# A change to a kernel

A Trainium2 kernel in Tile for eight cores. Each change is traced through the code before it is run; then its result is given, and at the end why.

## The inputs

From the reference program:

~~~python
kernel_name = 'mk_adaln_d1_jaxref_r8_2bd802'
~~~

The reference program's inputs, by name, type and shape, before any split over the cores:

~~~text
L0_attn_x: bfloat16 [8, 512, 128]
L0_attn_Wqkv: bfloat16 [384, 128]
L0_attn_bqkv: bfloat16 [384]
L0_attn_Wout: bfloat16 [128, 128]
L0_attn_bout: bfloat16 [128]
L0_attn_gamma: bfloat16 [128]
L0_attn_beta: bfloat16 [128]
L0_ffn_ln1_w: bfloat16 [128]
L0_ffn_ln1_b: bfloat16 [128]
L0_ffn_w_qkv: bfloat16 [128, 384]
L0_ffn_w_proj: bfloat16 [128, 128]
L0_ffn_ln2_w: bfloat16 [128]
L0_ffn_ln2_b: bfloat16 [128]
L0_ffn_gate_w: bfloat16 [128, 8]
L0_ffn_gate_b: bfloat16 [8]
L0_ffn_w1: bfloat16 [8, 128, 512]
L0_ffn_w2: bfloat16 [8, 512, 128]
L0_c: bfloat16 [8, 128]
L0_wmod: bfloat16 [128, 768]
~~~

## The kernel

This version passes the check below. Lines that stand in the diff are not repeated here, as marked.

~~~python
import numpy as np
import concourse.bass as bass
import concourse.tile as tile
from concourse import mybir
F32 = mybir.dt.float32
BF = mybir.dt.bfloat16
FH = mybir.dt.float16
U32 = mybir.dt.uint32
A = mybir.AluOpType
AF = mybir.ActivationFunctionType
PSUM = bass.MemoryType.PSUM
P = 128
NT = 4
# ... lines 14 to 48 stand in the diff
        wk = st.enter_context(tc.tile_pool(name="wk", bufs=3))
# ... lines 50 to 159 stand in the diff
        hT = cp.tile([P, NT, P], FH, name="hT")
        qk = cp.tile([P, NT, 2, P], FH, name="qk")
        vones = cp.tile([P, NT, H, 9], FH, name="vones")
        nc.gpsimd.memset(vones[:, :, :, 8:9], 1.0)
        v2 = cp.tile([P, NT, H, 9], FH, name="v2")
        nc.gpsimd.memset(v2[:, :, :, 8:9], 1.0)
# ... lines 166 to 189 stand in the diff
            nc.vector.tensor_scalar(out=rr[:], in0=qkp[:, 0:2, :], scalar1=0.0, scalar2=1e-4, op0=A.max, op1=A.add)
# ... lines 191 to 221 stand in the diff
            ao = wk.tile([P, H, HE], FH, name="ao")
            nc.vector.tensor_tensor(out=ao[:], in0=av[:, :, 0:8], in1=den[:, :, None].to_broadcast([P, H, HE]), op=A.mult)
            aT_p = mtile([P, P], FH)
            nc.tensor.transpose(aT_p[:], ao[:].rearrange("p h f -> p (h f)"), ident)
# ... lines 226 to 233 stand in the diff
            nc.vector.scalar_tensor_tensor(out=x1[:, i, :], in0=t1[:], scalar=rs, in1=xb[:, i, :], op0=A.mult, op1=A.add)
            mu, rs = ln_stats(x1[:, i, :])
# ... lines 236 to 248 stand in the diff
            nc.tensor.matmul(qp[:, 2, :], xnT[:], w2qkv[:, 2 * P:3 * P], start=False, stop=True)
            if i == 0:
                ksum = wk.tile([P, 1], F32, name="ksum")
                nc.vector.tensor_reduce(out=ksum[:], in_=qp[:, 1, :], axis=mybir.AxisListType.X, op=A.add)
# ... lines 253 to 260 stand in the diff
            for half in range(2):
                sps = sp.tile([P, 2, 4, P], F32, name="s")
                for j in range(4):
# ... lines 264 to 271 stand in the diff
                    nc.tensor.matmul(acc[:, h, :], pt[:, i, kt, h, :], v2[:, kt, h, :], start=(kt == 0 and h == 0), stop=(kt == NT - 1 and h == H - 1))
            den = wk.tile([P, H], F32, name="den")
            nc.vector.reciprocal(out=den[:], in_=acc[:, :, 8])
            ao = wk.tile([P, H, HE], FH, name="ao")
            nc.vector.tensor_tensor(out=ao[:], in0=acc[:, :, 0:8], in1=den[:, :, None].to_broadcast([P, H, HE]), op=A.mult)
            aT_p = mtile([P, P], FH)
# ... lines 278 to 299 stand in the diff
            nc.vector.max(out=mx[:], in_=lgs[:])
            ix = wk.tile([P, 8], U32, name="ix")
            nc.vector.max_index(out=ix[:], in_max=mx[:], in_values=lgs[:])
# ... lines 303 to 311 stand in the diff
                nc.tensor.matmul(xmp[:], xn[:], dg[:, 4 * hf:4 * hf + 4, :], start=True, stop=True)
                if hf == 0:
                    nc.vector.tensor_copy(out=xm[:, 0:4, :], in_=xmp[:])
# ... lines 315 to 354 stand in the diff
~~~

## The check

Each version is built for the chip and then run in the instruction-level simulator with its race detector on. The run must end, and the outputs must be finite and agree with the reference within bounds. A version can fail by a data race, a semaphore race, a deadlock, NaN or inf, wrong values, a read of memory that it has not written, or a refusal by the build. The simulator fills memory that was never written with NaN and refuses most reads of bytes that still belong to an earlier tile. Tile gives a tile its slot at its first write; tiles of one tag take their slots in the order in which the code first writes them, while other ready work may be reordered; a deadlock over slots is found when the kernel is built.

## Change 1, to the kernel above

~~~diff
--- before.py
+++ after.py
@@ -14,35 +14,34 @@
 H = 16
 HE = 8
 NE = 8
-SHIFT = 56.0
-ROWS = ["bq", "bk", "bv", "bout", "gamma", "beta", "ln1w", "ln1b", "ln2w", "ln2b", "c", "gate_b"]
-RI = {n: i for i, n in enumerate(ROWS)}
-NR = len(ROWS)
+ROWS_A = ["bq", "bk", "bv", "bout", "gamma", "beta"]
+ROWS_B = ["ln2w", "ln2b", "gate_b"]
+RI = {n: i for rows in (ROWS_A, ROWS_B) for i, n in enumerate(rows)}
+NR = len(ROWS_A)
+SHIFT = 72.0
 def input_shard_spec():
     ax = ("core_a", "core_b", "hbm")
     return {"L0_attn_x": (ax, None, None), "L0_c": (ax, None)}
 def _consts():
     ident = np.eye(P, dtype=np.float32)
-    causal = np.triu(np.ones((P, P), np.float32))
+    causal = np.triu(np.ones((64, 64), np.float32))
+    causal = np.concatenate([causal, causal], axis=0)
     m16 = (np.arange(P)[:, None] // HE == np.arange(H)[None, :]).astype(np.float32)
-    hm = m16.reshape(P, 4, 4).sum(1)
+    hm = np.repeat(m16.reshape(P, 4, 4).sum(1), P, axis=1)
     bd = np.repeat(m16, HE + 1, axis=1)
     code = np.concatenate([ident * (e + 1) - 1 for e in range(NE)], axis=1)
     iota8 = np.tile(np.arange(NE, dtype=np.float32), (P, 1))
-    sel = np.zeros((P, NR, P), np.float32)
+    sel = np.zeros((NR, NR, P), np.float32)
     for r in range(NR):
         sel[r, r] = 1
-    a = np.concatenate([ident, sel.reshape(P, -1)], axis=1).astype(np.float16)
-    b = np.concatenate([causal, hm, bd, iota8, code], axis=1).astype(np.float16)
-    return a, b
+    f = lambda *t: np.concatenate(t, axis=1).astype(np.float16)
+    return f(ident), f(sel.reshape(NR, -1)), f(causal, hm, bd), f(iota8, code)
 def kernel(tc, ins, outs):
     nc = tc.nc
     out = outs[0]
     I = {k[3:]: v for k, v in ins.items()}
     x, c = I["attn_x"], I["c"]
-    ca_np, cb_np = _consts()
-    ca_t = nc.inline_tensor(ca_np, name="ca_tab")
-    cb_t = nc.inline_tensor(cb_np, name="cb_tab")
+    tabs = [nc.inline_tensor(t, name=n) for t, n in zip(_consts(), ("t_id", "t_sel", "t_mask", "t_code"))]
     from contextlib import ExitStack
     with ExitStack() as st:
         cp = st.enter_context(tc.tile_pool(name="cp", bufs=1))
@@ -50,110 +49,119 @@
         sp = st.enter_context(tc.tile_pool(name="sp", bufs=2, space=PSUM))
         ap = st.enter_context(tc.tile_pool(name="ap", bufs=2, space=PSUM))
         mp = st.enter_context(tc.tile_pool(name="mp", bufs=2, space=PSUM))
-        xt = cp.tile([P, NT, P], BF, name="xt")
-        nc.sync.dma_start(out=xt[:], in_=x[0].rearrange("(t p) d -> p t d", p=P))
-        vec = cp.tile([NR, P], BF, name="vec")
-        nc.gpsimd.memset(vec[:], 0.0)
-        ca = cp.tile([P, P + NR * P], FH, name="ca")
-        nc.scalar.dma_start(out=ca[:], in_=ca_t[:])
-        nc.sync.dma_start(out=vec[RI["c"]:RI["c"] + 1, :], in_=c[:])
-        wq_n = cp.tile([P, 3, P], BF, name="wq_n")
-        nc.scalar.dma_start(out=wq_n[:], in_=I["attn_Wqkv"].rearrange("(j p) d -> p j d", p=P))
-        nc.sync.dma_start(out=vec[0:3, :], in_=I["attn_bqkv"][:].rearrange("(r d) -> r d", r=3))
-        wmod = cp.tile([P, 6 * P], BF, name="wmod")
-        nc.sync.dma_start(out=wmod[:], in_=I["wmod"][:])
-        for nm, key in (("bout", "attn_bout"), ("gamma", "attn_gamma"), ("beta", "attn_beta"),
-                        ("ln1w", "ffn_ln1_w"), ("ln1b", "ffn_ln1_b"), ("ln2w", "ffn_ln2_w"), ("ln2b", "ffn_ln2_b")):
-            nc.gpsimd.dma_start(out=vec[RI[nm]:RI[nm] + 1, :], in_=I[key][:].rearrange("(r d) -> r d", r=1))
-        nc.gpsimd.dma_start(out=vec[RI["gate_b"]:RI["gate_b"] + 1, 0:NE], in_=I["ffn_gate_b"][:].rearrange("(r d) -> r d", r=1))
-        wo_n = cp.tile([P, P], BF, name="wo_n")
-        nc.scalar.dma_start(out=wo_n[:], in_=I["attn_Wout"][:])
-        cb = cp.tile([P, cb_np.shape[1]], FH, name="cb")
-        nc.scalar.dma_start(out=cb[:], in_=cb_t[:])
-        w2qkv = cp.tile([P, 3 * P], BF, name="w2qkv")
-        nc.sync.dma_start(out=w2qkv[:], in_=I["ffn_w_qkv"][:])
-        wproj = cp.tile([P, P], BF, name="wproj")
-        nc.sync.dma_start(out=wproj[:], in_=I["ffn_w_proj"][:])
-        gw = cp.tile([P, NE], BF, name="gw")
-        nc.sync.dma_start(out=gw[:], in_=I["ffn_gate_w"][:])
-        w1 = cp.tile([P, NE, 512], BF, name="w1")
-        nc.sync.dma_start(out=w1[:], in_=I["ffn_w1"].rearrange("e d h -> d e h"))
+        def load(shape, dt, name, src, eng=nc.sync):
+            t = cp.tile(shape, dt, name=name)
+            eng.dma_start(out=t[:], in_=src)
+            return t
+        def row(v, r=1):
+            return v[:].rearrange("(r d) -> r d", r=r)
+        def col(v):
+            return v.rearrange("(p o) -> p o", o=1)
+        veca = cp.tile([len(ROWS_A), P], BF, name="veca")
+        vecb = cp.tile([len(ROWS_B), P], BF, name="vecb")
+        nc.gpsimd.memset(vecb[:], 0.0)
+        xt = load([P, NT, P], BF, "xt", x[0].rearrange("(t p) d -> p t d", p=P))
+        ident_t = load([P, P], FH, "ident", tabs[0][:], nc.scalar)
+        ccol = load([P, 1], BF, "ccol", col(c[0]), nc.scalar)
+        wq_n = load([P, 3, P], BF, "wq_n", I["attn_Wqkv"].rearrange("(j p) d -> p j d", p=P))
+        wmod = load([P, 6 * P], BF, "wmod", I["wmod"][:], nc.scalar)
+        nc.sync.dma_start(out=veca[0:3, :], in_=row(I["attn_bqkv"], 3))
+        sel_t = load([NR, NR * P], FH, "sel_t", tabs[1][:], nc.scalar)
+        nc.sync.dma_start(out=veca[3:4, :], in_=row(I["attn_bout"]))
+        nc.sync.dma_start(out=veca[4:5, :], in_=row(I["attn_gamma"]))
+        nc.sync.dma_start(out=veca[5:6, :], in_=row(I["attn_beta"]))
+        masks = load([P, P * 4 + 64 + 144], FH, "masks", tabs[2][:])
+        wo_n = load([P, P], BF, "wo_n", I["attn_Wout"][:])
+        lncol = cp.tile([P, 2], BF, name="lncol")
+        nc.sync.dma_start(out=lncol[:, 0:1], in_=col(I["ffn_ln1_w"]))
+        nc.sync.dma_start(out=lncol[:, 1:2], in_=col(I["ffn_ln1_b"]))
+        w2qkv = load([P, 3 * P], BF, "w2qkv", I["ffn_w_qkv"][:])
+        wproj = load([P, P], BF, "wproj", I["ffn_w_proj"][:])
+        nc.sync.dma_start(out=vecb[0:1, :], in_=row(I["ffn_ln2_w"]))
+        nc.sync.dma_start(out=vecb[1:2, :], in_=row(I["ffn_ln2_b"]))
+        nc.sync.dma_start(out=vecb[2:3, 0:NE], in_=row(I["ffn_gate_b"]))
+        gw = load([P, NE], BF, "gw", I["ffn_gate_w"][:])
+        codes = load([P, NE + NE * P], FH, "codes", tabs[3][:])
+        w1 = load([P, NE, 512], BF, "w1", I["ffn_w1"].rearrange("e d h -> d e h"))
         w2 = cp.tile([P, 4, NE, P], BF, name="w2")
         for cc in range(4):
             nc.sync.dma_start(out=w2[:, cc], in_=I["ffn_w2"][:, cc * P:(cc + 1) * P, :].rearrange("e p d -> p e d"))
-        ident = ca[:, 0:P]
+        ident = ident_t[:]
         def sel(r, n=P):
-            return ca[0:NR, P + RI[r] * P:P + RI[r] * P + n]
-        causal = cb[:, 0:P]
-        hm = cb[:, P:P + 4]
-        bd = cb[:, P + 4:P + 4 + 144]
-        iota8 = cb[:, P + 148:P + 156]
-        code = cb[:, P + 156:P + 156 + 1024]
+            k = len(ROWS_A) if r in ROWS_A else len(ROWS_B)
+            return sel_t[0:k, RI[r] * P:RI[r] * P + n]
+        causal = masks[:, 0:64]
+        hmd = masks[:, 64:64 + 512].rearrange("p (j t) -> p j t", j=4)
+        bd = masks[:, 576:576 + 144]
+        iota8 = codes[:, 0:NE]
+        code = codes[:, NE:NE + NE * P]
         identb = cp.tile([P, P], BF, name="identb")
         nc.vector.tensor_copy(out=identb[:], in_=ident)
-        hmf = cp.tile([P, 4], F32, name="hmf")
-        nc.gpsimd.tensor_copy(out=hmf[:], in_=hm)
         nhalf = cp.tile([P, 4], F32, name="nhalf")
         nc.gpsimd.memset(nhalf[:], -0.5)
-        nshift = cp.tile([P, 1], F32, name="nshift")
-        nc.gpsimd.memset(nshift[:], -SHIFT)
         def mtile(shape, dt=F32):
             return mp.tile(shape, dt, name="m")
-        vT = mtile([P, NR], BF)
-        nc.tensor.transpose(vT[:], vec[:], identb[0:NR, 0:NR])
-        vTs = cp.tile([P, NR], F32, name="vTs")
-        nc.vector.tensor_copy(out=vTs[:], in_=vT[:])
         th = cp.tile([P, 1], F32, name="th")
-        nc.scalar.activation(th[:], vTs[:, RI["c"]:RI["c"] + 1], AF.Tanh, scale=0.5)
-        hc = cp.tile([P, 1], F32, name="hc")
-        nc.vector.tensor_scalar(out=hc[:], in0=vTs[:, RI["c"]:RI["c"] + 1], scalar1=0.5, scalar2=None, op0=A.mult)
+        nc.scalar.activation(th[:], ccol[:], AF.Tanh, scale=0.5)
         sc = cp.tile([P, 1], FH, name="sc")
-        nc.vector.scalar_tensor_tensor(out=sc[:], in0=th[:], scalar=1.0, in1=hc[:], op0=A.add, op1=A.mult)
+        nc.vector.scalar_tensor_tensor(out=sc[:], in0=th[:], scalar=1.0, in1=ccol[:], op0=A.add, op1=A.mult)
+        wT_p = mtile([P, 3, P], BF)
+        for j in range(3):
+            nc.tensor.transpose(wT_p[:, j, :], wq_n[:, j, :], identb[:])
+        wT = cp.tile([P, 3, P], BF, name="wT")
+        nc.scalar.copy(wT[:], wT_p[:])
         modT = mtile([P, 2])
         for j in range(2):
             nc.tensor.matmul(modT[:, j:j + 1], wmod[:, j * P:(j + 1) * P], sc[:], start=(j == 0), stop=(j == 1))
         mods = cp.tile([P, 2], F32, name="mods")
-        nc.vector.tensor_copy(out=mods[:, 0:1], in_=modT[:, 0:1])
-        nc.vector.tensor_scalar(out=mods[:, 1:2], in0=modT[:, 1:2], scalar1=1.0, scalar2=None, op0=A.add)
-        wT_p = mtile([P, 4, P], BF)
-        for j in range(3):
-            nc.tensor.transpose(wT_p[:, j, :], wq_n[:, j, :], identb[:])
-        nc.tensor.transpose(wT_p[:, 3, :], wo_n[:], identb[:])
-        wT = cp.tile([P, 4, P], BF, name="wT")
-        nc.scalar.copy(wT[:], wT_p[:])
+        nc.vector.tensor_scalar(out=mods[:, 0:1], in0=modT[:, 0:1], scalar1=0.5, scalar2=None, op0=A.mult)
+        nc.vector.tensor_scalar(out=mods[:, 1:2], in0=modT[:, 1:2], scalar1=0.5, scalar2=1.0, op0=A.mult, op1=A.add)
         scb = cp.tile([P, P], FH, name="scb")
         nc.gpsimd.tensor_copy(out=scb[:], in_=sc[:, 0:1].to_broadcast([P, P]))
-        mb_p = mtile([P, 4, P])
-        nc.tensor.matmul(mb_p[:], scb[:], wmod[:, 2 * P:6 * P], start=True, stop=True)
+        woT = cp.tile([P, P], BF, name="woT")
         mb = cp.tile([P, 4, P], F32, name="mb")
-        nc.scalar.copy(mb[:], mb_p[:])
-        vb_p = mtile([P, 4, P])
-        for k, r in enumerate(("gamma", "beta", "ln2w", "ln2b")):
-            nc.tensor.matmul(vb_p[:, k, :], sel(r), vec[:], start=(k == 0), stop=(k == 3))
-        vb = cp.tile([P, 4, P], F32, name="vb")
-        nc.scalar.copy(vb[:], vb_p[:])
         gg = cp.tile([P, 2, P], F32, name="gg")
         sg = cp.tile([P, 2, P], F32, name="sg")
-        gsrc = mb[:, 0:4:3, :]
-        nc.vector.tensor_scalar(out=sg[:], in0=gsrc, scalar1=0.0, scalar2=2.0, op0=A.is_ge, op1=A.mult)
-        nc.vector.scalar_tensor_tensor(out=gg[:], in0=sg[:], scalar=-1.0, in1=gsrc, op0=A.add, op1=A.mult)
-        nc.vector.tensor_scalar(out=gg[:], in0=gg[:], scalar1=0.25, scalar2=None, op0=A.max)
-        nc.vector.scalar_tensor_tensor(out=gg[:], in0=sg[:], scalar=-1.0, in1=gg[:], op0=A.add, op1=A.mult)
         gam = cp.tile([P, P], F32, name="gam")
-        nc.gpsimd.tensor_tensor(out=gam[:], in0=gg[:, 0, :], in1=vb[:, 0, :], op=A.mult)
         gbe = cp.tile([P, P], F32, name="gbe")
-        nc.gpsimd.tensor_tensor(out=gbe[:], in0=gg[:, 0, :], in1=vb[:, 1, :], op=A.mult)
         cb1 = cp.tile([P, P], F32, name="cb1")
-        nc.gpsimd.tensor_scalar(out=cb1[:], in0=mb[:, 2, :], scalar1=1.0, scalar2=None, op0=A.add)
         xb = cp.tile([P, NT, P], F32, name="xb")
-        nc.gpsimd.tensor_tensor(out=xb[:], in0=xt[:], in1=gbe[:, None, :].to_broadcast([P, NT, P]), op=A.add)
+        vb = cp.tile([P, 2, P], F32, name="vb")
+        def setup2():
+            wo_p = mtile([P, P], BF)
+            nc.tensor.transpose(wo_p[:], wo_n[:], identb[:])
+            nc.scalar.copy(woT[:], wo_p[:])
+            mb_p = mtile([P, 4, P])
+            nc.tensor.matmul(mb_p[:], scb[:], wmod[:, 2 * P:6 * P], start=True, stop=True)
+            nc.scalar.activation(mb[:], mb_p[:], AF.Copy, scale=0.5)
+            gsrc = mb[:, 0:4:3, :]
+            nc.gpsimd.tensor_scalar(out=sg[:], in0=gsrc, scalar1=0.0, scalar2=2.0, op0=A.is_ge, op1=A.mult)
+            nc.gpsimd.tensor_scalar(out=sg[:], in0=sg[:], scalar1=-1.0, scalar2=1.0, op0=A.add, op1=A.mult)
+            nc.gpsimd.tensor_tensor(out=gg[:], in0=sg[:], in1=gsrc, op=A.mult)
+            nc.gpsimd.tensor_scalar(out=gg[:], in0=gg[:], scalar1=0.25, scalar2=None, op0=A.max)
+            nc.gpsimd.tensor_tensor(out=gg[:], in0=sg[:], in1=gg[:], op=A.mult)
+            va = wk.tile([P, 2, P], F32, name="va")
+            va_p = mtile([P, 2, P])
+            for k, r in enumerate(("gamma", "beta")):
+                nc.tensor.matmul(va_p[:, k, :], sel(r), veca[:], start=(k == 0), stop=(k == 1))
+            nc.scalar.copy(va[:], va_p[:])
+            nc.gpsimd.tensor_tensor(out=gam[:], in0=gg[:, 0, :], in1=va[:, 0, :], op=A.mult)
+            nc.gpsimd.tensor_tensor(out=gbe[:], in0=gg[:, 0, :], in1=va[:, 1, :], op=A.mult)
+            for i in range(NT):
+                nc.gpsimd.tensor_tensor(out=xb[:, i, :], in0=xt[:, i, :], in1=gbe[:], op=A.add)
+            nc.gpsimd.tensor_scalar(out=cb1[:], in0=mb[:, 2, :], scalar1=1.0, scalar2=1.0, op0=A.add, op1=A.mult)
+        def setup3():
+            vb_p = mtile([P, 2, P])
+            for k, r in enumerate(("ln2w", "ln2b")):
+                nc.tensor.matmul(vb_p[:, k, :], sel(r), vecb[:], start=(k == 0), stop=(k == 1))
+            nc.scalar.copy(vb[:], vb_p[:])
         def ln_stats(src, eps=1e-5):
             s6 = wk.tile([P, 6], F32, name="s6")
             nc.vector.bn_stats(out=s6[:], in_=src)
             mv = wk.tile([P, 2], F32, name="mv")
             nc.vector.bn_aggr(out=mv[:], in_=s6[:])
             ve = wk.tile([P, 1], F32, name="ve")
-            nc.vector.tensor_scalar(out=ve[:], in0=mv[:, 1:2], scalar1=eps, scalar2=None, op0=A.add)
+            nc.gpsimd.tensor_scalar(out=ve[:], in0=mv[:, 1:2], scalar1=eps, scalar2=None, op0=A.add)
             rs = wk.tile([P, 1], F32, name="rs")
             nc.gpsimd.tensor_tensor(out=rs[:], in0=ve[:], in1=nhalf[:, 0:1], op=A.pow)
             return mv[:, 0:1], rs[:]
@@ -166,24 +174,27 @@
         ktok = cp.tile([P, NT, P], FH, name="ktok")
         x1 = cp.tile([P, NT, P], F32, name="x1")
         h2 = cp.tile([P, NT, P], F32, name="h2")
+        h2h = cp.tile([P, NT, P], FH, name="h2h")
         q2 = cp.tile([P, NT, P], FH, name="q2")
         k2m = cp.tile([P, NT, 4, P], FH, name="k2m")
         kr = cp.tile([P, 4], F32, name="kr")
         pt = cp.tile([P, NT, NT, H, P], BF, name="pt")
         fin = cp.tile([P, NT, P], BF, name="fin")
-        def stage_a(i):
+        def stage_a(i, mid=None):
             mu, rs = ln_stats(xt[:, i, :])
             xh = wk.tile([P, P], FH, name="xh")
             nc.vector.tensor_scalar(out=xh[:], in0=xt[:, i, :], scalar1=mu, scalar2=rs, op0=A.subtract, op1=A.mult)
             xT = mtile([P, P], FH)
             nc.tensor.transpose(xT[:], xh[:], ident)
             nc.vector.tensor_scalar(out=hT[:, i, :], in0=xT[:], scalar1=mods[:, 1:2], scalar2=mods[:, 0:1], op0=A.mult, op1=A.add)
+            if mid:
+                mid()
             qkp = mtile([P, 3, P])
             for j, r in enumerate(("bq", "bk")):
                 nc.tensor.matmul(qkp[:, j, :], wT[:, j, :], hT[:, i, :], start=(j == 0), stop=False)
-                nc.tensor.matmul(qkp[:, j, :], vec[:], sel(r), start=False, stop=False)
+                nc.tensor.matmul(qkp[:, j, :], veca[:], sel(r), start=False, stop=False)
             nc.tensor.matmul(qkp[:, 2, :], hT[:, i, :], wT[:, 2, :], start=False, stop=False)
-            nc.tensor.matmul(qkp[:, 2, :], sel("bv"), vec[:], start=False, stop=True)
+            nc.tensor.matmul(qkp[:, 2, :], sel("bv"), veca[:], start=False, stop=True)
             ee = wk.tile([P, 2, P], F32, name="ee")
             nc.scalar.activation(ee[:], qkp[:, 0:2, :], AF.Exp)
             rr = wk.tile([P, 2, P], F32, name="rr")
@@ -191,31 +202,34 @@
             nc.vector.scalar_tensor_tensor(out=qk[:, i], in0=ee[:], scalar=1.0, in1=rr[:], op0=A.min, op1=A.add)
             nc.scalar.copy(vones[:, i, :, 0:8], qkp[:, 2, :].rearrange("p (h f) -> p h f", h=H))
             km = wk.tile([P, 4, P], FH, name="km")
-            for j in range(4):
-                nc.gpsimd.tensor_scalar(out=km[:, j, :], in0=qk[:, i, 1, :], scalar1=hmf[:, j:j + 1], scalar2=1.0, op0=A.mult, op1=A.mult)
-            if i < NT - 1:
-                kT = mtile([P, P], FH)
-                nc.tensor.transpose(kT[:], qk[:, i, 1, :], ident)
-                nc.scalar.copy(ktok[:, i, :], kT[:])
-            am = wk.tile([P, 4, 4, P], BF, name="am", bufs=2)
-            for half in range(2):
-                sps = sp.tile([P, 2, 4, P], F32, name="s")
+            nc.vector.tensor_tensor(out=km[:], in0=qk[:, i, 1, None, :].to_broadcast([P, 4, P]), in1=hmd, op=A.mult)
+            kT = mtile([P, P], FH)
+            nc.tensor.transpose(kT[:], qk[:, i, 1, :], ident)
+            nc.scalar.copy(ktok[:, i, :], kT[:])
+            am = wk.tile([P, 4, 4, 64], BF, name="am", bufs=2)
+            sps = sp.tile([P, 4, 4, 64], F32, name="s")
+            for s in range(2):
                 for j in range(4):
-                    for g2 in range(2):
-                        g = half * 2 + g2
-                        nc.tensor.matmul(sps[:, g2, j, :], km[32 * g:32 * g + 32, j, :], qk[32 * g:32 * g + 32, i, 0, :], start=True, stop=True)
-                nc.vector.tensor_tensor(out=am[:, 2 * half:2 * half + 2], in0=sps[:],
-                                        in1=causal[:, None, None, :].to_broadcast([P, 2, 4, P]), op=A.mult)
+                    for g in (0, 2, 1, 3):
+                        nc.tensor.matmul(sps[64 * s:64 * s + 64, g, j, :], km[32 * g:32 * g + 32, j, 64 * s:64 * s + 64],
+                                         qk[32 * g:32 * g + 32, i, 0, 64 * s:64 * s + 64], start=True, stop=True)
+            nc.vector.tensor_tensor(out=am[:], in0=sps[:], in1=causal[:, None, None, :].to_broadcast([P, 4, 4, 64]), op=A.mult)
             av = ap.tile([P, H, 9], F32, name="acc")
-            if i > 0:
-                kv = mtile([P, 144])
+            ss = [1] if i == 0 else [0, 1]
+            kv = mtile([P, 2, 144])
+            for s in ss:
                 for t in range(i):
-                    nc.tensor.matmul(kv[:], ktok[:, t, :], vones[:, t].rearrange("p h f -> p (h f)"), start=(t == 0), stop=(t == i - 1))
-                kvs = wk.tile([P, 144], BF, name="kvs")
-                nc.vector.tensor_tensor(out=kvs[:], in0=kv[:], in1=bd, op=A.mult)
-                nc.tensor.matmul(av[:].rearrange("p h f -> p (h f)"), qk[:, i, 0, :], kvs[:], start=True, stop=False)
-            for h in range(H):
-                nc.tensor.matmul(av[:, h, :], am[:, h // 4, h % 4, :], vones[:, i, h, :], start=(i == 0 and h == 0), stop=(h == H - 1))
+                    nc.tensor.matmul(kv[:, s, :], ktok[:, t, :], vones[:, t].rearrange("p h f -> p (h f)"), start=(s == ss[0] and t == 0), stop=False)
+                if s == 1:
+                    nc.tensor.matmul(kv[:, 1, :], ktok[0:64, i, :], vones[0:64, i].rearrange("p h f -> p (h f)"), start=(i == 0), stop=True)
+            kvs = wk.tile([P, 2, 144], BF, name="kvs")
+            nc.vector.tensor_tensor(out=kvs[:, ss[0]:2, :], in0=kv[:, ss[0]:2, :], in1=bd[:, None, :].to_broadcast([P, len(ss), 144]), op=A.mult)
+            for s in range(2):
+                r = slice(64 * s, 64 * s + 64)
+                if s in ss:
+                    nc.tensor.matmul(av[r].rearrange("p h f -> p (h f)"), qk[:, i, 0, r], kvs[:, s, :], start=True, stop=False)
+                for h in range(H):
+                    nc.tensor.matmul(av[r, h, :], am[r, h // 4, h % 4, :], vones[r, i, h, :], start=(s not in ss and h == 0), stop=(h == H - 1))
             den = wk.tile([P, H], F32, name="den")
             nc.vector.tensor_scalar(out=den[:], in0=av[:, :, 8], scalar1=1e-4 * 8 ** 0.5, scalar2=None, op0=A.add)
             nc.vector.reciprocal(out=den[:], in_=den[:])
@@ -226,8 +240,8 @@
             aT = wk.tile([P, P], FH, name="aT")
             nc.vector.tensor_copy(out=aT[:], in_=aT_p[:])
             op = mtile([P, P])
-            nc.tensor.matmul(op[:], aT[:], wT[:, 3, :], start=True, stop=False)
-            nc.tensor.matmul(op[:], sel("bout"), vec[:], start=False, stop=True)
+            nc.tensor.matmul(op[:], aT[:], woT[:], start=True, stop=False)
+            nc.tensor.matmul(op[:], sel("bout"), veca[:], start=False, stop=True)
             mu, rs = ln_stats(op[:])
             t1 = wk.tile([P, P], F32, name="t1")
             nc.vector.scalar_tensor_tensor(out=t1[:], in0=op[:], scalar=mu, in1=gam[:], op0=A.subtract, op1=A.mult)
@@ -236,13 +250,14 @@
             t2 = wk.tile([P, P], F32, name="t2")
             nc.vector.scalar_tensor_tensor(out=t2[:], in0=x1[:, i, :], scalar=mu, in1=cb1[:], op0=A.subtract, op1=A.mult)
             nc.vector.scalar_tensor_tensor(out=h2[:, i, :], in0=t2[:], scalar=rs, in1=mb[:, 1, :], op0=A.mult, op1=A.add)
+            nc.gpsimd.tensor_copy(out=h2h[:, i, :], in_=h2[:, i, :])
             mu, rs = ln_stats(h2[:, i, :])
             hh = wk.tile([P, P], FH, name="hh")
             nc.vector.tensor_scalar(out=hh[:], in0=h2[:, i, :], scalar1=mu, scalar2=rs, op0=A.subtract, op1=A.mult)
             hhT = mtile([P, P], FH)
             nc.tensor.transpose(hhT[:], hh[:], ident)
             xnT = wk.tile([P, P], FH, name="xnT")
-            nc.vector.tensor_scalar(out=xnT[:], in0=hhT[:], scalar1=vTs[:, RI["ln1w"]:RI["ln1w"] + 1], scalar2=vTs[:, RI["ln1b"]:RI["ln1b"] + 1], op0=A.mult, op1=A.add)
+            nc.vector.tensor_scalar(out=xnT[:], in0=hhT[:], scalar1=lncol[:, 0:1], scalar2=lncol[:, 1:2], op0=A.mult, op1=A.add)
             qp = mtile([P, 3, P])
             nc.tensor.matmul(qp[:, 0, :], w2qkv[:, 0:P], xnT[:], start=True, stop=False)
             nc.tensor.matmul(qp[:, 1, :], w2qkv[:, P:2 * P], xnT[:], start=False, stop=False)
@@ -253,8 +268,7 @@
                 nc.vector.tensor_scalar(out=kr[:, 0:1], in0=ksum[:], scalar1=1.0 / P, scalar2=None, op0=A.mult)
             kc = wk.tile([P, P], FH, name="kc")
             nc.vector.tensor_scalar(out=kc[:], in0=qp[:, 1, :], scalar1=kr[:, 0:1], scalar2=None, op0=A.subtract)
-            for j in range(4):
-                nc.vector.tensor_scalar(out=k2m[:, i, j, :], in0=kc[:], scalar1=hmf[:, j:j + 1], scalar2=None, op0=A.mult)
+            nc.vector.tensor_tensor(out=k2m[:, i], in0=kc[:, None, :].to_broadcast([P, 4, P]), in1=hmd, op=A.mult)
             nc.vector.tensor_copy(out=q2[:, i, :], in_=qp[:, 0, :])
             nc.vector.tensor_copy(out=v2[:, i, :, 0:8], in_=qp[:, 2, :].rearrange("p (h f) -> p h f", h=H))
         def block(kt, qt):
@@ -264,8 +278,8 @@
                     for g2 in range(2):
                         g = half * 2 + g2
                         nc.tensor.matmul(sps[:, g2, j, :], k2m[32 * g:32 * g + 32, kt, j, :], q2[32 * g:32 * g + 32, qt, :], start=True, stop=True)
-                nc.scalar.activation(pt[:, qt, kt, 8 * half:8 * half + 8, :], sps[:].rearrange("p a b q -> p (a b) q"), AF.Exp, bias=nshift[:, 0:1], scale=8 ** -0.5)
-        def stage_b(i):
+                nc.scalar.activation(pt[:, qt, kt, 8 * half:8 * half + 8, :], sps[:].rearrange("p a b q -> p (a b) q"), AF.Exp, bias=-SHIFT, scale=8 ** -0.5)
+        def stage_b(i, cc):
             acc = ap.tile([P, H, 9], F32, name="acc")
             for kt in range(NT):
                 for h in range(H):
@@ -278,22 +292,21 @@
             nc.tensor.transpose(aT_p[:], ao[:].rearrange("p h f -> p (h f)"), ident)
             aT = wk.tile([P, P], FH, name="aT")
             nc.vector.tensor_copy(out=aT[:], in_=aT_p[:])
-            yp = mtile([P, P])
-            nc.tensor.matmul(yp[:], aT[:], wproj[:], start=True, stop=True)
-            h3 = wk.tile([P, P], F32, name="h3")
-            nc.vector.tensor_tensor(out=h3[:], in0=yp[:], in1=h2[:, i, :], op=A.add)
+            h3 = ap.tile([P, P], F32, name="acc")
+            nc.tensor.matmul(h3[:], aT[:], wproj[:], start=True, stop=False)
+            nc.tensor.matmul(h3[:], ident, h2h[:, i, :], start=False, stop=False)
             mu, rs = ln_stats(h3[:])
             t3 = wk.tile([P, P], F32, name="t3")
-            nc.vector.scalar_tensor_tensor(out=t3[:], in0=h3[:], scalar=mu, in1=vb[:, 2, :], op0=A.subtract, op1=A.mult)
+            nc.vector.scalar_tensor_tensor(out=t3[:], in0=h3[:], scalar=mu, in1=vb[:, 0, :], op0=A.subtract, op1=A.mult)
             xn = wk.tile([P, P], FH, name="xn")
-            nc.vector.scalar_tensor_tensor(out=xn[:], in0=t3[:], scalar=rs, in1=vb[:, 3, :], op0=A.mult, op1=A.add)
+            nc.vector.scalar_tensor_tensor(out=xn[:], in0=t3[:], scalar=rs, in1=vb[:, 1, :], op0=A.mult, op1=A.add)
             xT_p = mtile([P, P], FH)
             nc.tensor.transpose(xT_p[:], xn[:], ident)
             xT = wk.tile([P, P], FH, name="xT3")
             nc.vector.tensor_copy(out=xT[:], in_=xT_p[:])
             lg = mtile([P, NE])
             nc.tensor.matmul(lg[:], xT[:], gw[:], start=True, stop=False)
-            nc.tensor.matmul(lg[:], sel("gate_b"), vec[:, 0:NE], start=False, stop=True)
+            nc.tensor.matmul(lg[:], sel("gate_b"), vecb[:, 0:NE], start=False, stop=True)
             lgs = wk.tile([P, NE], F32, name="lgs")
             nc.vector.tensor_copy(out=lgs[:], in_=lg[:])
             mx = wk.tile([P, 8], F32, name="mx")
@@ -303,9 +316,9 @@
             ixf = wk.tile([P, 1], F32, name="ixf")
             nc.vector.tensor_copy(out=ixf[:], in_=ix[:, 0:1])
             dg = wk.tile([P, NE, P], FH, name="dg")
-            nc.vector.tensor_scalar(out=dg[:].rearrange("p e t -> p (e t)"), in0=code, scalar1=ixf[:, 0:1], scalar2=None, op0=A.is_equal)
+            nc.vector.tensor_scalar(out=dg[:].rearrange("p e t -> p (e t)"), in0=code, scalar1=ixf[:, 0:1], scalar2=0.5, op0=A.is_equal, op1=A.mult)
             oh = wk.tile([P, NE], F32, name="oh")
-            nc.vector.tensor_scalar(out=oh[:], in0=iota8, scalar1=ixf[:, 0:1], scalar2=0.5, op0=A.is_equal, op1=A.mult)
+            nc.vector.tensor_scalar(out=oh[:], in0=iota8, scalar1=ixf[:, 0:1], scalar2=None, op0=A.is_equal)
             xm = wk.tile([P, NE, P], FH, name="xm")
             for hf in range(2):
                 xmp = mtile([P, 4, P])
@@ -315,40 +328,47 @@
                 else:
                     nc.scalar.copy(xm[:, 4:8, :], xmp[:])
             hp = mtile([P, 4, P])
-            for cc in range(4):
+            for ch in range(4):
                 for e in range(NE):
-                    nc.tensor.matmul(hp[:, cc, :], w1[:, e, cc * P:(cc + 1) * P], xm[:, e, :], start=(cc == 0 and e == 0), stop=(cc == 3 and e == NE - 1))
+                    nc.tensor.matmul(hp[:, ch, :], w1[:, e, ch * P:(ch + 1) * P], xm[:, e, :], start=(ch == 0 and e == 0), stop=(ch == 3 and e == NE - 1))
             g = wk.tile([P, 4, P], BF, name="g")
             sq = wk.tile([P, 4, P], F32, name="sq")
-            nc.scalar.activation(sq[:], hp[:], AF.Square)
+            nc.scalar.activation(sq[:], hp[:], AF.Square, scale=2.0)
             nc.vector.tensor_scalar(out=sq[:], in0=sq[:], scalar1=0.044715, scalar2=1.0, op0=A.mult, op1=A.add)
             nc.vector.tensor_tensor(out=sq[:], in0=sq[:], in1=hp[:], op=A.mult)
-            nc.scalar.activation(sq[:], sq[:], AF.Tanh, scale=0.7978845608028654)
+            nc.scalar.activation(sq[:], sq[:], AF.Tanh, scale=2 * 0.7978845608028654)
             nc.vector.scalar_tensor_tensor(out=g[:], in0=sq[:], scalar=1.0, in1=hp[:], op0=A.add, op1=A.mult)
             ym = wk.tile([P, NE, P], BF, name="ym")
             for hf in range(2):
                 yq = mtile([P, 4, P])
-                for cc in range(4):
-                    nc.tensor.matmul(yq[:], g[:, cc, :], w2[:, cc, 4 * hf:4 * hf + 4, :], start=(cc == 0), stop=(cc == 3))
+                for ch in range(4):
+                    nc.tensor.matmul(yq[:], g[:, ch, :], w2[:, ch, 4 * hf:4 * hf + 4, :], start=(ch == 0), stop=(ch == 3))
                 nc.vector.tensor_tensor(out=ym[:, 4 * hf:4 * hf + 4, :], in0=yq[:], in1=oh[:, 4 * hf:4 * hf + 4, None].to_broadcast([P, 4, P]), op=A.mult)
-            mo = mtile([P, P])
             for e in range(NE):
-                nc.tensor.matmul(mo[:], ident, ym[:, e, :], start=(e == 0), stop=(e == NE - 1))
+                nc.tensor.matmul(h3[:], ident, ym[:, e, :], start=False, stop=(e == NE - 1))
             t4 = wk.tile([P, P], F32, name="t4")
-            nc.vector.tensor_tensor(out=t4[:], in0=mo[:], in1=h3[:], op=A.add)
-            nc.vector.tensor_tensor(out=t4[:], in0=t4[:], in1=gg[:, 1, :], op=A.mult)
+            nc.vector.tensor_tensor(out=t4[:], in0=h3[:], in1=gg[:, 1, :], op=A.mult)
             nc.vector.tensor_tensor(out=fin[:, i, :], in0=t4[:], in1=x1[:, i, :], op=A.add)
+            cc.remote_dma_broadcast_einops(every[:, i], fin[:, i, :], remote_sem=cc.sems[i], repeat="R p f -> S p R f")
+            cc.wait_inc(cc.sems[i], 16, acquire=[every[:, i]])
+            nc.sync.dma_start(out=out[:, i * P:(i + 1) * P, :].rearrange("r p d -> p r d"), in_=every[:, i])
+        stage_a(0, setup2)
+        setup3()
+        for i in range(1, NT):
+            stage_a(i)
         for i in range(NT):
-            stage_a(i)
             for kt in range(i + 1):
-                block(kt, i)
+                if max(kt, i) < NT - 1:
+                    block(kt, i)
             for qt in range(i):
-                block(i, qt)
-        for i in range(NT):
-            stage_b(i)
-        every = cp.tile([P, 8, NT * P], BF, name="every")
-        with tc.collective(replica_groups=[list(range(8))], shared_outs=[every[:]], sems=1) as cc:
-            (recv,) = cc.sems
-            cc.remote_dma_broadcast_einops(every[:], fin[:].rearrange("p t d -> p (t d)"), remote_sem=recv, repeat="R p f -> S p R f")
-            cc.wait_inc(recv, 16, acquire=[every[:]])
-        nc.sync.dma_start(out=out[:].rearrange("r (t p) d -> p (r t) d", p=P), in_=every[:].rearrange("p r (t d) -> p (r t) d", t=NT))
+                if i < NT - 1:
+                    block(i, qt)
+        every = cp.tile([P, NT, 8, P], BF, name="every")
+        with tc.collective(replica_groups=[list(range(8))], shared_outs=[every[:]], sems=NT) as cc:
+            for qt in range(NT):
+                for kt in range(NT):
+                    if max(kt, qt) == NT - 1:
+                        block(kt, qt)
+                if qt > 0:
+                    stage_b(qt - 1, cc)
+            stage_b(NT - 1, cc)
~~~

### Trace

1. Hunks in order.
 - Constants: rows split into `ROWS_A` (6) and `ROWS_B` (3), causal 64 wide, `hm` repeated to 512 columns, `SHIFT` 72, four tables.
 - Loads: `veca`, `vecb`, `ccol`, `lncol`, `masks`, `codes`.
 - Setup: `sc` loses its factor 0.5; `setup2` and `setup3` are deferred; several VectorE operations go to GpSimd.
 - `stage_a`: `km` in one operation, `sps` as `[P, 4, 4, 64]`, scores per 64-token half, `kv` as `[P, 2, 144]`, `av` per half.
 - `block`: bias is an immediate.
 - `stage_b`: `h3` becomes an "acc" PSUM tile held open across the MoE.
 - Tail: blocks and `stage_b` are interleaved inside the collective, with four semaphores.

2. Do the table widths agree? `masks` is 64 + 512 + 144 = 720, and the load has 4·128 + 64 + 144 = 720. `codes` is 8 + 1024. `sel_t` is 6 × 768. For `sel("ln2w")` k is 3 and RI is 0, so the lhsT is `[3,128]` against `vecb` `[3,128]`. `veca` rows 0:3, 3, 4 and 5 all get a DMA. `vecb` is memset before its partial gate row. Every row read has a writer.

3. Scale bookkeeping. `sc` = (tanh(c/2)+1)·c is twice silu. `mods` multiplies by 0.5, and `mb` is copied with `scale=0.5`, so the factor is undone. For gg, `sg` becomes 0 or 2, then ±1; `sg*gsrc` is the magnitude, followed by max 0.25 and the sign again. In the MoE, `dg` carries 0.5, so `hp` is half. `Square` with scale 2 restores x², and Tanh with scale 2·0.798 restores the argument. `(tanh+1)*hp` is then gelu, and `oh` is now 1. The values balance.

4. Does `SHIFT = 72.0` drive a denominator to zero? `kr` subtracts the mean of the first 128 keys per feature, so those scores average about zero and the row maximum is at least about zero. exp(-72) is about 5e-32, which is normal in BF and F32. Terms that underflow lie at least about e^-15 below the maximum. The bias is an immediate, and the Trainium skill's ScalarE page allows scale and bias as immediates. Whether the builder takes this constant is not printed.

5. Operands. `lncol` is BF `[P,1]`, and both scalars share a dtype, which VectorE accepts. GpSimd reads `mv`, `mb`, `sg`, `va`, `xt` and `gbe`, all SBUF. `h3` enters each VectorE instruction as its only PSUM tensor.

6. PSUM space and slots. "s" is 4·4·64·4 = 4096 B, as before: two banks, two slots. "acc" has two one-bank slots, "m" two, for eight in all. In `stage_b(0)`, acc and `h3` fill the two "acc" slots. acc(1) waits for `ao(0)`, and h3(1) takes acc(1)'s slot after `ao(1)` or h3(0)'s after `t4(0)`, whose inputs do not need acc(1). In "m", `hp` is held until `g`, then `yq` follows; no third live tile is needed. No slot cycle appears.

7. `kv` bits. At i = 0, `ss=[1]`, the t loop is empty, and the local matmul starts. At i = 2, s=0 t=0 starts and clears the bank, t=1 adds, s=1 t=0 finds clear bits and overwrites, then t=1 and the local half add. At i = 3 there is one more t. At i = 0, `kvs[:, 1:2]` is written and only s=1 is read. `ktok[:, i]` is written for every i.

8. `av` bits. s=0 writes partitions 0..63 and s=1 writes 64..127, which are different quadrants, so each start clears only its own. At i = 0, s=0, the h=0 start clears and later h overwrite their own columns. K=64 row tiles 0 and 64 land in different quadrants of the bank, so no conflict arises there.

9. `h3` stays open while `ln_stats(h3[:])` reads it. No other tile shares the bank, so the bits stay set and the later `start=False` matmuls add. Tile orders the read against the matmuls. The final `t4` reads the full sum. Rounding through `h2h` in FH is of the size of `xn` in FH.

10. Score matmuls in `stage_a`: which bank does each g write? The lines are `for g in (0, 2, 1, 3):` and `nc.tensor.matmul(sps[64 * s:64 * s + 64, g, j, :], km[32 * g:32 * g + 32, ...`. The stride of g is 4·64·4 = 1024 B. So g=0 covers bytes 0..1023 and g=1 covers 1024..2047, both in the first bank; g=2 and g=3 share the second. Before, `[P, 2, 4, P]` had a g2 stride of 2048 B, one bank per row tile within a tile.
 At s=0, j=0: g=0 is row tile 0 into bank 0, g=2 is row tile 64 into bank 1, g=1 is row tile 32 into bank 0, g=3 is row tile 96 into bank 1. At j=1, g=0 returns to bank 0 after g=1. At s=1, j=3 the pattern is the same on partitions 64..127. Each s uses one pair of quadrants, so g=0 and g=1 meet in one bank × quadrant.

11. Is anything ordering g=0 against g=1? They have different K rows and disjoint columns, so no data dependency exists. The Trainium skill's TensorE page has matmuls on distinct row groups running concurrently, with starts about 4 ns apart, while N=64 streams for about 27 ns warm. One matmul between them leaves about 8 ns, so they overlap. Completion in program order does not separate their writes. The PSUM page says two TensorE writes from different row tiles of one tiling mode into one bank × quadrant collide, and that software must synchronise them. Tile gives two TensorE instructions queue order only, which the Tile page does not count as enough across row tiles. The order (0, 2, 1, 3) avoids neighbouring same-bank writes, but it adds no wait.

12. Does `block` have the same fault? It keeps `sps[:, g2, j, :]` with a 2048 B stride, one row tile per bank within a tile. Slot reuse passes through an ACT read, so it is ordered.

13. Blocks and the tail. The first loops cover all pairs with maximum at most 2; the collective covers those with maximum 3. Before `stage_b(0)`, `block(3,0)` has run, and `stage_b(3)` follows all of qt=3. Each `cc.sems[i]` has one broadcast and one wait of 16, and the store reads `every[:, i]` after the acquire. The four counts are separate.

14. Weighing. Arithmetic, bits, slots and the tail close on printed lines. What remains open is step 10: row tiles 0 and 32, and 64 and 96, write one bank × quadrant with nothing between them, from the first `stage_a`. The doubt is whether the detector treats row-tile concurrency as a conflict when another matmul stands between. The forecast is a PSUM bank conflict.

Verdict before the run: it fails with a data race (chance of passing: 42 in 100).

### Result

The version failed with a data race.

~~~text
concourse.bass_interp.WorkerRaceCondition: Worker process crashed during simulation: 1 (exit code 1), 2 (exit code 1), 3 (exit code 1), 4 (exit code 1), 5 (exit code 1), 6 (exit code 1), 7 (exit code 1), 8 (exit code 1)
Worker 1 raised bass_rust.PsumBankConflict: PSUM bank conflict (core 0): PE WRITE(s_254) and the earlier PE WRITE(s_254) both use PSUM bank 0, partitions 0-31, and nothing orders them: the earlier instruction is PE instruction #38 and engine PE is only synchronized with PE instructions through #34. PSUM collision: two Tensor Engine matmuls from different row tiles (stationary operands at SBUF partitions 0 and 32, tiling mode 32x64) write the same PSUM bank quadrant (partitions 0-63 and 0-63) without ordering. The PE array runs different row tiles of one tiling mode concurrently; on trn2 this i [cut]
Prior Instruction I-255 :  PE Matmult out=[dt.float32@s_254_set:[[1024, 64], [1, 64]]] in=[dt.float16@qk_185_set:[[1024, 32], [1, 64]], dt.float16@km_248_set:[[512, 32], [1, 64]]] start_tensor_calc=True stop_tensor_calc=True tile_size=(32, 64) tile_position=(0, 0) ldweights=False  layer=timed_kernel
Current Instruction I-257 :  PE Matmult out=[dt.float32@s_254_set+256:[[1024, 64], [1, 64]]] in=[dt.float16@qk_185_set+32768:[[1024, 32], [1, 64]], dt.float16@km_248_set+16384:[[512, 32], [1, 64]]] start_tensor_calc=True stop_tensor_calc=True tile_size=(32, 64) tile_position=(32, 0) ldweights=False  layer=timed_kernel
Prior Instruction Traceback:
File "kernel.py", line 355, in kernel
stage_a(0, setup2)
File "kernel.py", line 214, in stage_a
nc.tensor.matmul(sps[64 * s:64 * s + 64, g, j, :], km[32 * g:32 * g + 32, j, 64 * s:64 * s + 64],
~~~

## Trying a fix

Steps 10 and 11 found it: I-255 (row tile 0) and I-257 (row tile 32, offset 256 floats, 1024 B) write bank 0, quadrant 0-31, unordered; the printed message is cut. A repair must give every g its own bank, as the two "s" slots allow.

~~~diff
--- before.py
+++ after.py
@@ -208,11 +208,14 @@
             nc.scalar.copy(ktok[:, i, :], kT[:])
             am = wk.tile([P, 4, 4, 64], BF, name="am", bufs=2)
-            sps = sp.tile([P, 4, 4, 64], F32, name="s")
-            for s in range(2):
-                for j in range(4):
-                    for g in (0, 2, 1, 3):
-                        nc.tensor.matmul(sps[64 * s:64 * s + 64, g, j, :], km[32 * g:32 * g + 32, j, 64 * s:64 * s + 64],
-                                         qk[32 * g:32 * g + 32, i, 0, 64 * s:64 * s + 64], start=True, stop=True)
-            nc.vector.tensor_tensor(out=am[:], in0=sps[:], in1=causal[:, None, None, :].to_broadcast([P, 4, 4, 64]), op=A.mult)
+            for half in range(2):
+                sps = sp.tile([P, 2, 4, P], F32, name="s")
+                for s in range(2):
+                    for j in range(4):
+                        for g2 in range(2):
+                            g = half * 2 + g2
+                            nc.tensor.matmul(sps[64 * s:64 * s + 64, g2, j, 0:64], km[32 * g:32 * g + 32, j, 64 * s:64 * s + 64],
+                                             qk[32 * g:32 * g + 32, i, 0, 64 * s:64 * s + 64], start=True, stop=True)
+                nc.vector.tensor_tensor(out=am[:, 2 * half:2 * half + 2], in0=sps[:, :, :, 0:64],
+                                        in1=causal[:, None, None, :].to_broadcast([P, 2, 4, 64]), op=A.mult)
             av = ap.tile([P, H, 9], F32, name="acc")
             ss = [1] if i == 0 else [0, 1]
~~~

The g2 stride becomes 2048 B, so each bank of a tile sees one row tile, and the VectorE read orders reuse of the slot. The tile stays at 4096 B, so eight banks still suffice; only written columns are read. The mixed K=128 and K=64 matmuls in kv and av use one row tile per quadrant and mode. Unrun parts remain a risk: the open h3 group, SHIFT, fp16 rounding before the gate, and the four broadcasts. Chance of passing: 76 in 100.

The patched version stopped with an error in the simulator.

~~~text
concourse.bass_interp.WorkerFailure: Worker process crashed during simulation: 1 (exit code 1), 2 (exit code 1), 3 (exit code 1), 4 (exit code 1), 5 (exit code 1), 6 (exit code 1), 7 (exit code 1), 8 (exit code 1)
Worker 1 raised RuntimeError: Attempt to read from psum tensor acc_1197 but that data is in the middle of an accumulation group.
(The other workers' errors are in this exception's `raised`, and on stderr.)
~~~

### A second try, on top of the first

The first fault is gone: the run passes the score matmuls, and a second fault that it hid now shows. The message refuses a read of acc_1197, most likely `h3`, in the middle of an accumulation group. In `stage_b`, `h3` is started by the `wproj` matmul, continued by the `h2h` matmul with `stop=False`, and closed only by the last `ym` matmul. Between them `ln_stats(h3[:])` and `t3` read it. Step 9 weighed the bits, which hold, but not the open group. The added `stop=False` line sets the fault off. A repair can close the group before those reads, and has to still deliver residual plus MoE in one PSUM sum. A fresh "acc" tile, started from `aT` and `h2h` again, does this without adding to a closed group or giving VectorE two PSUM inputs.

~~~diff
--- before.py
+++ after.py
@@ -298,5 +298,5 @@
             h3 = ap.tile([P, P], F32, name="acc")
             nc.tensor.matmul(h3[:], aT[:], wproj[:], start=True, stop=False)
-            nc.tensor.matmul(h3[:], ident, h2h[:, i, :], start=False, stop=False)
+            nc.tensor.matmul(h3[:], ident, h2h[:, i, :], start=False, stop=True)
             mu, rs = ln_stats(h3[:])
             t3 = wk.tile([P, P], F32, name="t3")
@@ -348,8 +348,11 @@
                     nc.tensor.matmul(yq[:], g[:, ch, :], w2[:, ch, 4 * hf:4 * hf + 4, :], start=(ch == 0), stop=(ch == 3))
                 nc.vector.tensor_tensor(out=ym[:, 4 * hf:4 * hf + 4, :], in0=yq[:], in1=oh[:, 4 * hf:4 * hf + 4, None].to_broadcast([P, 4, P]), op=A.mult)
+            mo = ap.tile([P, P], F32, name="acc")
+            nc.tensor.matmul(mo[:], aT[:], wproj[:], start=True, stop=False)
+            nc.tensor.matmul(mo[:], ident, h2h[:, i, :], start=False, stop=False)
             for e in range(NE):
-                nc.tensor.matmul(h3[:], ident, ym[:, e, :], start=False, stop=(e == NE - 1))
+                nc.tensor.matmul(mo[:], ident, ym[:, e, :], start=False, stop=(e == NE - 1))
             t4 = wk.tile([P, P], F32, name="t4")
-            nc.vector.tensor_tensor(out=t4[:], in0=h3[:], in1=gg[:, 1, :], op=A.mult)
+            nc.vector.tensor_tensor(out=t4[:], in0=mo[:], in1=gg[:, 1, :], op=A.mult)
             nc.vector.tensor_tensor(out=fin[:, i, :], in0=t4[:], in1=x1[:, i, :], op=A.add)
             cc.remote_dma_broadcast_einops(every[:, i], fin[:, i, :], remote_sem=cc.sems[i], repeat="R p f -> S p R f")
~~~

Both groups now close before any read, and `mo` repeats the same products, so the values stand. Three "acc" tiles per `stage_b` turn over two slots: `mo` follows `acc`, and the next `h3` waits only for an earlier tile's last read, so no cycle forms. `aT` lives longer but has three buffers. The MoE scaling, the gate under fp16 rounding and the four broadcasts have not been judged by a run and carry the remaining risk. Chance of passing: 80 in 100.

The patched version passed the check.

The run confirms both mends together. The separated banks cure the race. Closing `h3` meets a simulator rule, since hardware allows a synchronised mid-group read. The patched version was not run on a chip. It gives up the `h3` group held across the MoE, repeats two matmuls, splits the causal multiply and leaves half of each score bank unused. "A repair must give every g its own bank" is too strong: an ordering wait would also do. Nor must a repair of the second fault deliver residual plus MoE in one PSUM sum: the kernel before the change kept `h3` in SBUF and let VectorE add it to the MoE sum.

## Why change 1 failed

The rule for the race is in the Trainium skill's PSUM page: different row tiles of one tiling mode may not write one bank × quadrant at the same time, and software has to order them. Tile gives two TensorE writes queue order only. Before the change, the 2048 B stride of g2 kept the row tiles of one score tile in separate banks, and the VectorE read ordered reuse of a slot.

The second fault falls under a rule of the simulator, as its message states it: data of a PSUM tensor may not be read in the middle of an accumulation group. Before the change, the `yp` matmul carried `stop=True` before its read, and `h3` lay in SBUF.

A chip may be harmed by the race: for two such row tiles the page measured `PSUM_COLLISION` (status 1004) at 4 or more columns per matmul, and these write 64. For the second fault it allows a synchronised read of a partial sum. This kernel on a chip: not run.

The trace in hindsight. The forecast was right. Steps 10 and 11 decided it, and the result settles step 14's doubt: a matmul in between does not order the two writes. Step 12 holds: `block` keeps a 2048 B stride for g2.

Step 9 argued that the bits of `h3` survive the reads and that Tile orders them. The second run contradicts neither, but it shows what the step left out: the simulator refuses a read while the group is open. Step 14's summary that what remained open was step 10 therefore fell short.

Step 4 left the builder's handling of the immediate bias open; the build took it, since the first race was already reported in simulation. The patched version passed with `SHIFT`, the `h2h` rounding and the four broadcasts unchanged, so their values lie within the check's bounds.

To carry over. When a change shrinks or reshapes a PSUM tile that matmuls from different row tiles fill, recompute the byte stride of the index that selects the row tile. Below 2048 B, two row tiles can share a bank. That is a fault where they run in one tiling mode, also write the same quadrant and nothing orders the writes; alternating the issue order does not order them. When a change holds a PSUM sum open for longer, also look for every read between its `start=True` and its `stop=True`; the simulator refuses such a read even where the bits would survive it.
